# A change to a kernel

A Trainium2 kernel in Tile for eight cores. Each change is traced through the code before it is run; then its result is given, and at the end why.

## The inputs

From the reference program:

~~~python
kernel_name = 'mk_seq_preln_d1_jaxref_r8_82383b'
~~~

The reference program's inputs, by name, type and shape, before any split over the cores:

~~~text
L0_attn_x: bfloat16 [1, 2048, 128]
L0_attn_Wk: bfloat16 [128, 128]
L0_attn_Wv: bfloat16 [128, 128]
L0_attn_Wr: bfloat16 [128, 128]
L0_attn_Wo: bfloat16 [128, 128]
L0_attn_time_decay: bfloat16 [128]
L0_attn_time_first: bfloat16 [128]
L0_attn_mix_k: bfloat16 [1, 1, 128]
L0_attn_mix_v: bfloat16 [1, 1, 128]
L0_attn_mix_r: bfloat16 [1, 1, 128]
L0_ffn_router_w: bfloat16 [128, 8]
L0_ffn_w1: bfloat16 [8, 128, 512]
L0_ffn_b1: bfloat16 [8, 512]
L0_ffn_w2: bfloat16 [8, 128, 512]
L0_ffn_b2: bfloat16 [8, 512]
L0_ffn_w3: bfloat16 [8, 512, 128]
L0_ffn_b3: bfloat16 [8, 128]
~~~

## The kernel

This version passes the check below. Lines that stand in the diff are not repeated here, as marked.

~~~python
import numpy as np
import concourse.bass as bass
from concourse import mybir
from concourse.masks import make_identity
F32 = mybir.dt.float32
BF = mybir.dt.bfloat16
# ... lines 7 to 14 stand in the diff
    nc = tc.nc
    x, out = ins["L0_attn_x"], outs[0]
    tab = np.zeros((8, 17), np.float32)
    for r in range(8):
        for s in range(8):
            tab[r, s] = 256.0 * (r - 1 - s) if s < r else 0.0
            tab[r, 8 + s] = 0.0 if s < r else NEG
        tab[r, 16] = 1.0 if r else 0.0
    tabd = nc.inline_tensor(tab, name="ctab")
    pid = nc.sync.partition_id()
    with (
        tc.tile_pool(name="cst", bufs=1) as cst,
        tc.tile_pool(name="wts", bufs=1) as wts,
# ... lines 28 to 318 stand in the diff
~~~

## The check

Each version is built for the chip and then run in the instruction-level simulator with its race detector on. The run must end, and the outputs must be finite and agree with the reference within bounds. A version can fail by a data race, a semaphore race, a deadlock, NaN or inf, wrong values, a read of memory that it has not written, or a refusal by the build. The simulator fills memory that was never written with NaN and refuses most reads of bytes that still belong to an earlier tile. Tile gives a tile its slot at its first write; tiles of one tag take their slots in the order in which the code first writes them, while other ready work may be reordered; a deadlock over slots is found when the kernel is built. The race detector takes semaphore waits and drains, with what follows from them, as order. Queue order serves between TensorE's matmuls and transposes, except in the row-tile case below; on another engine it does not order a compute instruction's write after an earlier compute instruction's read, whatever the distance. It also counts as data races, when nothing orders them, two engines on one PSUM bank and 32-partition quadrant, reads included; two matmuls from different row tiles of one tiling mode into one bank and quadrant; and two Pool instructions in which different Q7 cores both read or both write the same 16 partitions, the cores being counted from each operand's start partition. A wait on an engine's compute instruction covers its earlier compute instructions. Most reads of SBUF or PSUM bytes last written under another tensor's name are refused, padding included.

## Change 1, to the kernel above

~~~diff
--- before.py
+++ after.py
@@ -7,8 +7,11 @@
 ACT = mybir.ActivationFunctionType
 OP = mybir.AluOpType
 AX = mybir.AxisListType
+ENG = mybir.EngineType
 N = 256
 NEG = -1.0e38
+UNF = 4
+NPE = 4
 def input_shard_spec():
     return {}
 def kernel(tc, ins, outs):
@@ -28,291 +31,418 @@
         tc.tile_pool(name="wk", bufs=1) as wk,
         tc.tile_pool(name="hp", bufs=4) as hp,
         tc.tile_pool(name="ps", bufs=1, space=bass.MemoryType.PSUM) as ps,
+        tc.tile_pool(name="dr", bufs=1, space=bass.MemoryType.DRAM) as dr,
+        tc.manual_schedule(engines={ENG.PE, ENG.Activation, ENG.DVE, ENG.Pool, ENG.SP}),
     ):
+        V, A, G, T = nc.vector, nc.scalar, nc.gpsimd, nc.tensor
         def psum(shape, dt, name, tag):
-            return ps.tile(shape, dt, name=name, tag=tag, bufs={"h1": 3, "h2": 3, "m": 2}[tag])
-        nc.scalar.preload_act_table_set("natural_log_exp_and_others")
+            return ps.tile(shape, dt, name=name, tag=tag, bufs={"a": 3, "b": 3, "m": 1, "y": 1}[tag])
+        def t_(name, dt=F32, n=N):
+            return wk.tile([128, n], dt, name=name)
+        A.preload_act_table_set("natural_log_exp_and_others")
         xs = wk.tile([128, 2, 128], BF, name="xs")
         nc.sync.dma_start(
-            out=xs[:], in_=x[0, bass.ds(pid * 256, 256), :].rearrange("(p j) c -> p j c", j=2)
+            out=xs[:], in_=x[0, bass.ds(pid * 256, 256), :].rearrange("(j p) c -> p j c", j=2)
         )
         xh = wk.tile([1, 128], BF, name="xh")
         nc.sync.dma_start(out=xh[:], in_=x[0, bass.ds((pid * 256 + 2047) % 2048, 1), :])
         tb = cst.tile([128, 17], F32, name="tb")
         nc.sync.dma_start(out=tb[:], in_=tabd[bass.ds(pid, 1), :].partition_broadcast(128))
-        wkv = {}
-        for n in ("Wk", "Wv", "Wr", "Wo"):
+        wkv, cols = {}, {}
+        for n, m in (("Wk", "mix_k"), ("Wv", "mix_v"), ("Wr", "mix_r"), ("Wo", None)):
+            if m:
+                cols[m] = cst.tile([128, 1], BF, name=m)
+                A.dma_start(out=cols[m][:], in_=ins["L0_attn_" + m][0, 0, :].rearrange("(p o) -> p o", o=1))
             wkv[n] = wts.tile([128, 128], BF, name=n)
-            nc.scalar.dma_start(out=wkv[n][:], in_=ins["L0_attn_" + n][:, :])
-        cols = {}
-        for n in ("mix_k", "mix_v", "mix_r", "time_decay", "time_first"):
-            cols[n] = cst.tile([128, 1], BF, name=n)
-            src = ins["L0_attn_" + n][0, 0, :] if n[0] == "m" else ins["L0_attn_" + n][:]
-            nc.gpsimd.dma_start(out=cols[n][:], in_=src.rearrange("(p o) -> p o", o=1))
-        rw = cst.tile([128, 8], BF, name="rw")
-        nc.sync.dma_start(out=rw[:], in_=ins["L0_ffn_router_w"][:, :])
-        b1 = cst.tile([128, 8, 4], BF, name="b1")
-        b2 = cst.tile([128, 8, 4], BF, name="b2")
-        nc.sync.dma_start(out=b1[:], in_=ins["L0_ffn_b1"].rearrange("e (p j) -> p e j", j=4))
-        nc.sync.dma_start(out=b2[:], in_=ins["L0_ffn_b2"].rearrange("e (p j) -> p e j", j=4))
-        b3 = cst.tile([8, 128], BF, name="b3")
-        nc.sync.dma_start(out=b3[:], in_=ins["L0_ffn_b3"][:, :])
-        w1 = [wts.tile([128, 2, 512], BF, name=f"w1_{g}") for g in range(4)]
-        w2 = [wts.tile([128, 2, 512], BF, name=f"w2_{g}") for g in range(4)]
-        w3 = [wts.tile([128, 2, 4, 128], BF, name=f"w3_{g}") for g in range(4)]
-        for g in range(4):
-            e = slice(2 * g, 2 * g + 2)
-            nc.sync.dma_start(out=w1[g][:], in_=ins["L0_ffn_w1"][e].rearrange("e h f -> h e f"))
-            nc.sync.dma_start(out=w2[g][:], in_=ins["L0_ffn_w2"][e].rearrange("e h f -> h e f"))
-            nc.sync.dma_start(out=w3[g][:], in_=ins["L0_ffn_w3"][e].rearrange("e (p j) h -> p e j h", j=4))
-        epsc = cst.tile([128, 1], F32, name="epsc")
-        nc.vector.memset(epsc[:], 1e-5)
+            A.dma_start(out=wkv[n][:], in_=ins["L0_attn_" + n][:, :])
+        w1t = wts.tile([128, 8, 512], BF, name="w1t")
+        w2t = wts.tile([128, 8, 512], BF, name="w2t")
+        w1r = wts.tile([128, NPE, 512], BF, name="w1r")
+        w2r = wts.tile([128, NPE, 512], BF, name="w2r")
+        w3t = wts.tile([128, 8, 4, 128], BF, name="w3t")
+        def load12(g):
+            for wt, wr, n in ((w1t, w1r, "w1"), (w2t, w2r, "w2")):
+                src = ins["L0_ffn_" + n][2 * g : 2 * g + 2].rearrange("e h f -> h e f")
+                if 2 * g < NPE:
+                    return_ = nc.sync.dma_start(out=wr[:, 2 * g : 2 * g + 2, :], in_=src)
+                else:
+                    nc.sync.dma_start(out=wt[0:127, 2 * g : 2 * g + 2, :], in_=src[0:127])
+        def load3(g):
+            nc.sync.dma_start(
+                out=w3t[:, 2 * g : 2 * g + 2], in_=ins["L0_ffn_w3"][2 * g : 2 * g + 2].rearrange("e (p j) h -> p e j h", j=4)
+            )
+        load12(0)
+        load12(1)
+        load3(0)
+        load12(2)
+        load3(1)
         idb = cst.tile([128, 128], BF, name="idb")
         make_identity(nc, idb[:])
+        cpm = cst.tile([128, 128], BF, name="cpm")
+        G.affine_select(
+            out=cpm[:], in_=idb[:], pattern=[[0, 128]], compare_op=OP.is_ge, fill=-1.0, base=126, channel_multiplier=-1
+        )
+        for n in ("time_decay", "time_first"):
+            cols[n] = cst.tile([128, 1], BF, name=n)
+            G.dma_start(out=cols[n][:], in_=ins["L0_attn_" + n][:].rearrange("(p o) -> p o", o=1))
+        ng = wk.tile([2 * (8 - NPE), 512], BF, name="ng")
+        G.dma_start(out=ng[0 : 8 - NPE, :], in_=ins["L0_ffn_w1"][NPE:8, 127, :])
+        G.dma_start(out=ng[8 - NPE :, :], in_=ins["L0_ffn_w2"][NPE:8, 127, :])
+        G.dma_start(out=w1t[127:128, :, :], in_=ins["L0_ffn_b1"][:, :].unsqueeze(0))
+        G.dma_start(out=w2t[127:128, :, :], in_=ins["L0_ffn_b2"][:, :].unsqueeze(0))
+        rw = cst.tile([128, 2, 8], BF, name="rw")
+        G.dma_start(out=rw[:, 0, :], in_=ins["L0_ffn_router_w"][:, :])
+        G.dma_start(out=rw[:, 1, :], in_=ins["L0_ffn_router_w"][127:128, :].partition_broadcast(128))
+        b3 = cst.tile([8, 128], BF, name="b3")
+        G.dma_start(out=b3[:], in_=ins["L0_ffn_b3"][:, :])
+        tneg = cst.tile([128, N], F32, name="tneg")
+        G.iota(tneg[:], pattern=[[-1, N]], base=N - 1, channel_multiplier=0, allow_small_or_imprecise_dtypes=True)
         idf = cst.tile([128, 128], F32, name="idf")
-        nc.gpsimd.tensor_copy(idf[:], idb[:])
-        tneg = cst.tile([128, N], F32, name="tneg")
-        nc.gpsimd.iota(
-            tneg[:], pattern=[[-1, N]], base=N - 1, channel_multiplier=0, allow_small_or_imprecise_dtypes=True
-        )
-        wa, wb = {}, {}
-        for n, m in (("Wk", "mix_k"), ("Wv", "mix_v"), ("Wr", "mix_r")):
-            mf = cst.tile([128, 1], F32, name=m + "f")
-            mg = cst.tile([128, 1], F32, name=m + "g")
-            nc.vector.tensor_copy(mf[:], cols[m][:])
-            nc.vector.tensor_scalar(mg[:], cols[m][:], -1.0, 1.0, op0=OP.mult, op1=OP.add)
+        G.tensor_copy(idf[:], idb[:])
+        ms, den, num = t_("ms", n=N + 1), t_("den", n=N + 1), t_("num", n=N + 1)
+        da, db, bv = t_("da"), t_("db"), t_("bv")
+        G.memset(den[:, 0:1], 0.0)
+        G.memset(num[:, 0:1], 0.0)
+        G.memset(da[:, 0:1], 0.0)
+        epsc = cst.tile([128, 1], F32, name="epsc")
+        V.memset(epsc[:], 1e-5)
+        c40 = cst.tile([128, 1], F32, name="c40")
+        V.memset(c40[:], 40.0)
+        nhalf = cst.tile([128, 1], F32, name="nhalf")
+        V.memset(nhalf[:], -0.5)
+        xa = wk.tile([128, 2, 128], F32, name="xa")
+        V.memset(xa[:, :, 127:128], 1.0)
+        xab = wk.tile([128, 2, 128], BF, name="xab")
+        m8 = wk.tile([128, 2, 8], F32, name="m8")
+        V.memset(cpm[:, 127:128], 0.0)
+        wa, wb, mf, mg = {}, {}, {}, {}
+        def mixprep(n, m, e0, e1):
+            mf[n] = cst.tile([128, 1], F32, name=m + "f")
+            mg[n] = cst.tile([128, 1], F32, name=m + "g")
+            V.tensor_copy(mf[n][:], cols[m][:])
+            V.tensor_scalar(mg[n][:], cols[m][:], -1.0, 1.0, op0=OP.mult, op1=OP.add)
             wa[n] = wts.tile([128, 128], BF, name=n + "a")
             wb[n] = wts.tile([128, 128], BF, name=n + "b")
-            pw = psum([128, 128], BF, "pw", "h2")
-            nc.tensor.transpose(pw[:], wkv[n][:], idb[:])
-            nc.scalar.mul(wa[n][:], pw[:], mf[:])
-            nc.scalar.mul(wb[n][:], pw[:], mg[:])
-        pw = psum([128, 128], BF, "pw", "h2")
-        nc.tensor.transpose(pw[:], wkv["Wo"][:], idb[:])
-        WoT = wts.tile([128, 128], BF, name="WoT")
-        nc.scalar.copy(WoT[:], pw[:])
-        def layernorm(src, dst, rows, blocks, nm, flag=None):
-            st = wk.tile([rows, blocks, 6], F32, name=nm + "st")
-            mv = wk.tile([rows, blocks, 2], F32, name=nm + "mv")
-            rs = wk.tile([rows, blocks], F32, name=nm + "rs")
-            for j in range(blocks):
-                nc.vector.bn_stats(st[:, j, :], src[:, j, :])
-            for j in range(blocks):
-                nc.vector.bn_aggr(mv[:, j, :], st[:, j, :])
-            nc.scalar.activation(rs[:], mv[:, :, 1], ACT.Ln, bias=epsc[0:rows, :])
-            nc.scalar.activation(rs[:], rs[:], ACT.Exp, scale=-0.5)
-            if flag is not None:
-                nc.vector.tensor_mul(rs[:], rs[:], flag)
-            for j in range(blocks):
-                nc.vector.tensor_scalar(
-                    dst[:, j, :], src[:, j, :], mv[:, j, 0:1], rs[:, j : j + 1], op0=OP.subtract, op1=OP.mult
-                )
-        xn = wk.tile([128, 2, 128], BF, name="xn")
-        layernorm(xs[:], xn[:], 128, 2, "l1")
-        xnh = wk.tile([1, 1, 128], BF, name="xnh")
-        layernorm(xh[:].unsqueeze(1), xnh[:], 1, 1, "lh", flag=tb[0:1, 16:17])
+            pw = psum([128, 128], BF, "pw" + n, "a")
+            T.transpose(pw[:], wkv[n][:], idb[:])
+            for e, dst, s in ((e0, wa[n], mf[n]), (e1, wb[n], mg[n])):
+                if e is A:
+                    A.mul(dst[:], pw[:], s[:])
+                else:
+                    V.tensor_scalar_mul(dst[:], pw[:], s[:])
+        mixprep("Wk", "mix_k", A, V)
+        st = wk.tile([128, 3, 6], F32, name="st")
+        mv = wk.tile([128, 3, 2], F32, name="mv")
+        rs = wk.tile([128, 3], F32, name="rs")
+        xn = wk.tile([128, 3, 128], BF, name="xn")
+        flg = cst.tile([1, 1], BF, name="flg")
+        for j in range(2):
+            V.bn_stats(st[:, j, :], xs[:, j, :])
+        for j in range(2):
+            V.bn_aggr(mv[:, j, :], st[:, j, :])
+        A.activation(rs[:, 0:2], mv[:, 0:2, 1], ACT.Ln, bias=epsc[:])
+        A.activation(rs[:, 0:2], rs[:, 0:2], ACT.Exp, scale=-0.5)
+        V.bn_stats(st[0:1, 2, :], xh[:])
+        V.bn_aggr(mv[0:1, 2, :], st[0:1, 2, :])
+        A.activation(rs[0:1, 2:3], mv[0:1, 2, 1:2], ACT.Ln, bias=epsc[0:1, :])
+        A.activation(rs[0:1, 2:3], rs[0:1, 2:3], ACT.Exp, scale=-0.5)
+        for j in range(2):
+            V.tensor_scalar(
+                xn[:, j, :], xs[:, j, :], mv[:, j, 0:1], rs[:, j : j + 1], op0=OP.subtract, op1=OP.mult
+            )
+        V.tensor_copy(flg[:], tb[0:1, 16:17])
+        V.tensor_scalar(xn[0:1, 2, :], xh[:], mv[0:1, 2, 0:1], rs[0:1, 2:3], op0=OP.subtract, op1=OP.mult)
         xT = wk.tile([128, N + 1], BF, name="xT")
         pT = psum([128, 2, 128], BF, "pT", "m")
         for j in range(2):
-            nc.tensor.transpose(pT[:, j, :], xn[:, j, :], idb[:])
-        pH = psum([128, 1], F32, "pH", "m")
-        nc.tensor.matmul(pH[:], xnh[0:1, 0, :], idb[0:1, 0:1], start=True, stop=True)
-        nc.vector.tensor_copy(xT[:, 1 : N + 1].rearrange("c (p j) -> c j p", j=2), pT[:])
-        nc.scalar.copy(xT[:, 0:1], pH[:])
+            T.transpose(pT[:, j, :], xn[:, j, :], idb[:])
+        pH = psum([128, 1], F32, "pH", "y")
+        T.matmul(pH[:], xn[0:1, 2, :], flg[:], start=True, stop=True)
+        A.copy(xT[:, 1:129], pT[:, 0, :])
+        V.tensor_copy(xT[:, 129:257], pT[:, 1, :])
+        V.tensor_copy(xT[:, 0:1], pH[:])
+        mixprep("Wv", "mix_v", A, A)
+        mixprep("Wr", "mix_r", A, A)
+        def proj(n):
+            p = psum([128, N], F32, "p" + n, "a")
+            T.matmul(p[:], wa[n][:], xT[:, 1 : N + 1], start=True, stop=False)
+            T.matmul(p[:], wb[n][:], xT[:, 0:N], start=False, stop=True)
+            return p
         w = cst.tile([128, 1], F32, name="w")
-        nc.scalar.activation(w[:], cols["time_decay"][:], ACT.Exp)
-        nc.vector.tensor_scalar_mul(w[:], w[:], -1.0)
+        A.activation(w[:], cols["time_decay"][:], ACT.Exp)
+        V.tensor_scalar_mul(w[:], w[:], -1.0)
         u = cst.tile([128, 1], F32, name="u")
-        nc.vector.tensor_copy(u[:], cols["time_first"][:])
-        uw = cst.tile([128, 1], F32, name="uw")
-        nc.vector.tensor_scalar_mul(uw[:], w[:], -float(N - 1))
-        wD = cst.tile([128, 8], F32, name="wD")
-        nc.vector.scalar_tensor_tensor(wD[:], tb[:, 0:8], w[:], tb[:, 8:16], op0=OP.mult, op1=OP.add)
-        wbc = cst.tile([128, N], F32, name="wbc")
-        nc.vector.tensor_scalar(wbc[:], tneg[:], 0.0, w[:], op0=OP.mult, op1=OP.add)
-        def proj(n):
-            p = psum([128, N], F32, "p" + n, "h1")
-            nc.tensor.matmul(p[:], wa[n][:], xT[:, 1 : N + 1], start=True, stop=False)
-            nc.tensor.matmul(p[:], wb[n][:], xT[:, 0:N], start=False, stop=True)
-            return p
+        V.tensor_copy(u[:], cols["time_first"][:])
+        wbc, wtn = t_("wbc"), t_("wtn")
+        G.tensor_scalar(wbc[:], tneg[:], 0.0, w[:], op0=OP.mult, op1=OP.add)
+        G.tensor_scalar_mul(wtn[:], tneg[:], w[:])
+        def prep(e):
+            for wt, wr in ((w1t, w1r), (w2t, w2r)):
+                p = psum([128, 512], F32, "pp", "b")
+                T.matmul(p[0:127, :], cpm[:, 0:127], wr[:, e, :], start=True, stop=True)
+                yield lambda eng, wt=wt, p=p: (
+                    A.copy(wt[0:127, e, :], p[0:127, :]) if eng is A else V.tensor_copy(wt[0:127, e, :], p[0:127, :])
+                )
         kp = proj("Wk")
         vp = proj("Wv")
         rp = proj("Wr")
-        def t_(name, dt=F32):
-            return wk.tile([128, N], dt, name=name)
-        ms = wk.tile([128, N + 1], F32, name="ms")
-        den = wk.tile([128, N + 1], F32, name="den")
-        num = wk.tile([128, N + 1], F32, name="num")
+        pw = psum([128, 128], BF, "pwo", "m")
+        T.transpose(pw[:], wkv["Wo"][:], idb[:])
+        preps = [p for e in range(NPE) for p in prep(e)]
+        V.tensor_scalar_mul(ng[:], ng[:], -1.0)
         state = wk.tile([128, 3], F32, name="state")
         allst = wk.tile([128, 8, 3], F32, name="allst")
-        nc.gpsimd.memset(ms[:, 0:1], NEG)
-        nc.gpsimd.memset(den[:, 0:1], 0.0)
-        nc.gpsimd.memset(num[:, 0:1], 0.0)
-        da, db, bv = t_("da"), t_("db"), t_("bv")
-        nc.vector.tensor_tensor_scan(ms[:, 1 : N + 1], wbc[:], kp[:], NEG, op0=OP.add, op1=OP.max)
-        nc.vector.tensor_sub(db[:], kp[:], ms[:, 1 : N + 1])
-        nc.gpsimd.tensor_sub(da[:], ms[:, 0:N], ms[:, 1 : N + 1])
-        nc.scalar.activation(db[:], db[:], ACT.Exp)
-        nc.scalar.activation(da[:], da[:], ACT.Exp, bias=w[:])
-        nc.vector.tensor_mul(bv[:], db[:], vp[:])
-        nc.vector.tensor_tensor_scan(den[:, 1 : N + 1], da[:], db[:], 0.0, op0=OP.mult, op1=OP.add)
-        nc.vector.tensor_tensor_scan(num[:, 1 : N + 1], da[:], bv[:], 0.0, op0=OP.mult, op1=OP.add)
-        nc.gpsimd.tensor_copy(state[:, 2:3], ms[:, N : N + 1])
-        nc.gpsimd.tensor_copy(state[:, 1:2], den[:, N : N + 1])
-        nc.vector.tensor_copy(state[:, 0:1], num[:, N : N + 1])
+        wD = cst.tile([128, 8], F32, name="wD")
+        uw = cst.tile([128, 1], F32, name="uw")
+        E, z, Ed, Mw = t_("E"), t_("z"), t_("Ed"), t_("Mw")
+        er, sg, lB, Bi, An, As = (t_(n) for n in ("er", "sg", "lB", "Bi", "An", "As"))
+        P, Y = t_("P", BF), t_("Y", BF)
+        V.tensor_tensor_scan(ms[:, 1 : N + 1], wbc[:], kp[:], NEG, op0=OP.add, op1=OP.max)
+        preps[0](A)
+        V.tensor_sub(db[:], kp[:], ms[:, 1 : N + 1])
+        G.tensor_sub(da[:, 1:N], ms[:, 1:N], ms[:, 2 : N + 1])
+        V.tensor_add(ms[:, 0:1], kp[:, 0:1], u[:])
+        A.copy(state[:, 2:3], ms[:, N : N + 1])
+        A.activation(db[:], db[:], ACT.Exp)
+        V.scalar_tensor_tensor(E[:], kp[:], u[:], ms[:, 0:N], op0=OP.add, op1=OP.subtract)
+        V.tensor_scalar_max(E[:], E[:], -35.0)
+        A.activation(da[:, 1:N], da[:, 1:N], ACT.Exp, bias=w[:])
+        V.tensor_mul(bv[:], db[:], vp[:])
+        G.tensor_add(Mw[:], ms[:, 0:N], wtn[:])
+        G.tensor_add(z[:], E[:], Mw[:])
+        A.activation(E[:], E[:], ACT.Exp, scale=-1.0)
+        V.tensor_tensor_scan(den[:, 1 : N + 1], da[:], db[:], 0.0, op0=OP.mult, op1=OP.add)
+        V.tensor_tensor_scan(num[:, 1 : N + 1], da[:], bv[:], 0.0, op0=OP.mult, op1=OP.add)
+        A.activation(er[:], rp[:], ACT.Relu, bias=c40[:])
+        A.copy(state[:, 1:2], den[:, N : N + 1])
+        V.tensor_copy(state[:, 0:1], num[:, N : N + 1])
+        G.tensor_mul(Ed[:], E[:], den[:, 0:N])
         with tc.collective(replica_groups=[list(range(8))], shared_outs=[allst[:]], sems=1) as cc:
             (recv,) = cc.sems
             inc = cc.remote_dma_broadcast_einops(allst[:], state[:], remote_sem=recv, repeat="R p f -> S p R f")
             cc.wait_inc(recv, inc, acquire=[allst[:]])
-        E, ku, kuw, ms35 = t_("E"), t_("ku"), t_("kuw"), t_("ms35")
-        nc.gpsimd.tensor_scalar_add(ms35[:], ms[:, 0:N], -35.0)
-        nc.vector.scalar_tensor_tensor(ku[:], kp[:], u[:], ms35[:], op0=OP.add, op1=OP.max)
-        nc.gpsimd.tensor_sub(E[:], ku[:], ms[:, 0:N])
-        nc.scalar.activation(E[:], E[:], ACT.Exp, scale=-1.0)
-        er, lr, sg, lB, s2, Qi, z, A, Ed = (t_(n) for n in ("er", "lr", "sg", "lB", "s2", "Qi", "z", "A", "Ed"))
-        P, Y = t_("P", BF), t_("Y", BF)
-        nc.vector.tensor_scalar_max(er[:], rp[:], -40.0)
-        nc.scalar.activation(er[:], er[:], ACT.Exp, scale=-1.0)
-        nc.scalar.activation(lr[:], er[:], ACT.Ln, bias=1.0)
-        nc.scalar.activation(sg[:], lr[:], ACT.Exp, scale=-1.0)
-        nc.vector.scalar_tensor_tensor(kuw[:], tneg[:], w[:], ku[:], op0=OP.mult, op1=OP.add)
-        nc.gpsimd.tensor_mul(Ed[:], E[:], den[:, 0:N])
-        nc.scalar.activation(lB[:], Ed[:], ACT.Ln, bias=1.0)
-        nc.vector.tensor_mul(A[:], E[:], num[:, 0:N])
-        nc.vector.tensor_add(A[:], A[:], vp[:])
-        nc.vector.tensor_add(s2[:], lB[:], lr[:])
-        nc.scalar.activation(Qi[:], s2[:], ACT.Exp, scale=-1.0)
-        nc.gpsimd.tensor_add(z[:], kuw[:], lB[:])
-        nc.vector.tensor_mul(P[:], A[:], Qi[:])
+        A.activation(er[:], er[:], ACT.Exp, bias=c40[:], scale=-1.0)
+        A.activation(er[:], er[:], ACT.Ln, bias=1.0)
+        A.activation(sg[:], er[:], ACT.Exp, scale=-1.0)
+        V.tensor_mul(An[:], E[:], num[:, 0:N])
+        V.tensor_add(An[:], An[:], vp[:])
+        V.scalar_tensor_tensor(wD[:], tb[:, 0:8], w[:], tb[:, 8:16], op0=OP.mult, op1=OP.add)
+        V.tensor_scalar_mul(uw[:], w[:], -float(N - 1))
+        A.activation(lB[:], Ed[:], ACT.Ln, bias=1.0)
+        A.activation(Bi[:], lB[:], ACT.Exp, scale=-1.0)
+        V.tensor_mul(As[:], An[:], sg[:])
+        V.tensor_add(z[:], z[:], lB[:])
+        V.tensor_mul(P[:], As[:], Bi[:])
+        WoT = wts.tile([128, 128], BF, name="WoT")
+        A.copy(WoT[:], pw[:])
         mm = wk.tile([128, 8], F32, name="mm")
-        nc.vector.tensor_add(mm[:], allst[:, :, 2], wD[:])
         nM = wk.tile([128, 1], F32, name="nM")
-        nc.vector.tensor_reduce(nM[:], mm[:], axis=AX.X, op=OP.max, negate=True)
+        c1 = wk.tile([128, 1], F32, name="c1")
         ee = wk.tile([128, 8], F32, name="ee")
-        nc.scalar.activation(ee[:], mm[:], ACT.Exp, bias=nM[:])
         s0 = wk.tile([128, 2], F32, name="s0")
         j8 = wk.tile([128, 2, 8], F32, name="j8")
+        rd = wk.tile([128, 1], F32, name="rd")
+        o0 = wk.tile([128, 1], F32, name="o0")
+        lam, X = t_("lam"), t_("X")
+        V.tensor_add(mm[:], allst[:, :, 2], wD[:])
+        V.tensor_reduce(nM[:], mm[:], axis=AX.X, op=OP.max, negate=True)
+        V.tensor_add(c1[:], nM[:], uw[:])
+        A.activation(ee[:], mm[:], ACT.Exp, bias=nM[:])
+        H = [slice(0, 128), slice(128, 256)]
+        for h in range(2):
+            V.tensor_scalar(lam[:, H[h]], z[:, H[h]], c1[:], 40.0, op0=OP.add, op1=OP.min)
+            A.activation(lam[:, H[h]], lam[:, H[h]], ACT.Exp)
         for i in (1, 0):
-            nc.vector.scalar_tensor_tensor(
+            V.scalar_tensor_tensor(
                 j8[:, i, :], ee[:], 1.0, allst[:, :, i], op0=OP.mult, op1=OP.mult, accum_out=s0[:, i : i + 1]
             )
-        c0 = wk.tile([128, 1], F32, name="c0")
-        nc.scalar.activation(c0[:], s0[:, 1:2], ACT.Ln)
-        nc.vector.scalar_tensor_tensor(c0[:], nM[:], uw[:], c0[:], op0=OP.add, op1=OP.subtract)
-        o0 = wk.tile([128, 1], F32, name="o0")
-        nc.vector.reciprocal(o0[:], s0[:, 1:2])
-        nc.vector.tensor_mul(o0[:], o0[:], s0[:, 0:1])
-        lam, X = t_("lam"), t_("X")
-        nc.vector.tensor_scalar(lam[:], z[:], c0[:], 40.0, op0=OP.add, op1=OP.min)
-        nc.scalar.activation(lam[:], lam[:], ACT.Exp)
-        nc.scalar.activation(lam[:], lam[:], ACT.Ln, bias=1.0)
-        nc.scalar.activation(lam[:], lam[:], ACT.Exp, scale=-1.0)
-        nc.vector.scalar_tensor_tensor(X[:], sg[:], o0[:], P[:], op0=OP.mult, op1=OP.subtract)
-        nc.vector.tensor_mul(Y[:], X[:], lam[:])
-        x2 = wk.tile([128, 2, 128], F32, name="x2")
-        po = psum([128, 2, 128], F32, "po", "m")
-        for j in range(2):
-            for i, src in enumerate((P, Y)):
-                nc.tensor.matmul(po[:, j, :], src[:, bass.ds(j, 128, step=2)], WoT[:], start=i == 0, stop=i == 1)
-        nc.vector.tensor_add(x2[:], po[:], xs[:])
-        xn2 = wk.tile([128, 2, 128], F32, name="xn2")
-        layernorm(x2[:], xn2[:], 128, 2, "l2")
-        pT2 = psum([128, 2, 128], F32, "pT2", "m")
-        for j in range(2):
-            nc.tensor.transpose(pT2[:, j, :], xn2[:, j, :], idf[:])
-        xTb = wk.tile([128, 2, 128], BF, name="xTb")
-        xTf = wk.tile([128, 2, 128], F32, name="xTf")
-        nc.vector.tensor_copy(xTb[:], pT2[:])
-        nc.vector.tensor_copy(xTf[:], pT2[:])
+        V.reciprocal(rd[:], s0[:, 1:2])
+        V.tensor_mul(o0[:], rd[:], s0[:, 0:1])
+        for h in range(2):
+            A.activation(lam[:, H[h]], lam[:, H[h]], ACT.Ln, bias=1.0, scale=rd[:])
+        for h in range(2):
+            A.activation(lam[:, H[h]], lam[:, H[h]], ACT.Exp, scale=-1.0)
+        A.preload_act_table_set("silu_and_others")
+        for h in range(2):
+            V.scalar_tensor_tensor(X[:, H[h]], sg[:, H[h]], o0[:], P[:, H[h]], op0=OP.mult, op1=OP.subtract)
+        cc_done = V.tensor_mul(Y[:, H[0]], X[:, H[0]], lam[:, H[0]])
+        V.tensor_mul(Y[:, H[1]], X[:, H[1]], lam[:, H[1]])
+        for i, p in enumerate(preps[1:]):
+            p(A)
+        x2 = [wk.tile([128, 128], F32, name=f"x2_{j}") for j in range(2)]
+        xTb = [wk.tile([128, 128], BF, name=f"xTb{j}") for j in range(2)]
+        xTf = [wk.tile([128, 128], F32, name=f"xTf{j}") for j in range(2)]
+        st2 = wk.tile([128, 2, 6], F32, name="st2")
+        mv2 = wk.tile([128, 2, 2], F32, name="mv2")
+        rs2 = wk.tile([128, 2], F32, name="rs2")
         rwf = cst.tile([128, 8], F32, name="rwf")
-        nc.gpsimd.tensor_copy(rwf[:], rw[:])
-        pl = psum([128, 2, 8], F32, "pl", "m")
-        for j in range(2):
-            nc.tensor.matmul(pl[:, j, :], xTf[:, j, :], rwf[:], start=True, stop=True)
+        V.tensor_sub(rwf[:], rw[:, 0, :], rw[:, 1, :])
+        po = [psum([128, 128], F32, f"po{j}", "b") for j in range(2)]
+        for j in range(2):
+            T.matmul(po[j][:], idb[:], xs[:, j, :], start=True, stop=False)
+            T.matmul(po[j][:], P[:, H[j]], WoT[:], start=False, stop=False)
+        for j in range(2):
+            T.matmul(po[j][:], Y[:, H[j]], WoT[:], start=False, stop=True)
+        def ln2(j):
+            V.bn_stats(st2[:, j, :], po[j][:])
+            V.bn_aggr(mv2[:, j, :], st2[:, j, :])
+            V.tensor_scalar_add(rs2[:, j : j + 1], mv2[:, j, 1:2], 1e-5)
+            G.tensor_tensor(rs2[:, j : j + 1], rs2[:, j : j + 1], nhalf[:], op=OP.pow)
+        def norm2(j):
+            V.tensor_scalar(
+                xa[:, j, 0:127], po[j][:, 0:127], mv2[:, j, 0:1], rs2[:, j : j + 1], op0=OP.subtract, op1=OP.mult
+            )
+            A.copy(x2[j][:], po[j][:])
+            pt = psum([128, 128], F32, f"pt{j}", "m")
+            T.transpose(pt[:], xa[:, j, :], idf[:])
+            V.tensor_copy(xTb[j][:], pt[:])
+            A.copy(xTf[j][:], pt[:])
+            G.tensor_copy(xab[:, j, :], xa[:, j, :])
+        nl = wk.tile([128, 2], F32, name="nl")
         lg = wk.tile([128, 2, 8], F32, name="lg")
-        nc.vector.tensor_copy(lg[:], pl[:])
-        m8 = wk.tile([128, 2, 8], F32, name="m8")
-        nl = wk.tile([128, 2], F32, name="nl")
         pr = wk.tile([128, 2, 8], F32, name="pr")
         qr = wk.tile([128, 2, 8], F32, name="qr")
         sm = wk.tile([128, 2], F32, name="sm")
         rp8 = wk.tile([128, 2, 8], F32, name="rp8")
         cmb = wk.tile([128, 2, 8], F32, name="cmb")
-        for j in range(2):
-            nc.vector.max(m8[:, j, :], lg[:, j, :])
-        nc.vector.tensor_scalar_mul(nl[:], m8[:, :, 0], -0.5)
-        for j in range(2):
-            nc.scalar.activation(pr[:, j, :], lg[:, j, :], ACT.Tanh, bias=nl[:, j : j + 1], scale=0.5)
-        nc.vector.tensor_scalar(qr[:], pr[:], -1.0, 1.0, op0=OP.mult, op1=OP.add)
-        nc.vector.reciprocal(qr[:], qr[:])
-        for j in range(2):
-            nc.vector.scalar_tensor_tensor(
+        cT = [wk.tile([8, 128], BF, name=f"cT{j}") for j in range(2)]
+        def router_logits(j):
+            pl = psum([128, 8], F32, f"pl{j}", "m")
+            T.matmul(pl[:], xTf[j][:], rwf[:], start=True, stop=True)
+            V.tensor_copy(lg[:, j, :], pl[:])
+            V.max(m8[:, j, :], lg[:, j, :])
+            V.tensor_scalar_mul(nl[:, j : j + 1], m8[:, j, 0:1], -0.5)
+            V.memset(m8[:, j, 2:8], 3.0e38)
+            V.match_replace(rp8[:, j, :], m8[:, j, :], lg[:, j, :], -3.0e38)
+            V.tensor_tensor(rp8[:, j, :], rp8[:, j, :], lg[:, j, :], op=OP.not_equal)
+            A.activation(pr[:, j, :], lg[:, j, :], ACT.Tanh, bias=nl[:, j : j + 1], scale=0.5)
+        def router_probs(j):
+            V.tensor_scalar(qr[:, j, :], pr[:, j, :], -1.0, 1.0, op0=OP.mult, op1=OP.add)
+            V.reciprocal(qr[:, j, :], qr[:, j, :])
+            V.scalar_tensor_tensor(
                 pr[:, j, :], pr[:, j, :], 1.0, qr[:, j, :], op0=OP.add, op1=OP.mult, accum_out=sm[:, j : j + 1]
             )
-        nc.vector.reciprocal(sm[:], sm[:])
-        nc.vector.memset(m8[:, :, 2:8], 3.0e38)
-        for j in range(2):
-            nc.vector.match_replace(rp8[:, j, :], m8[:, j, :], lg[:, j, :], -3.0e38)
-        nc.vector.tensor_tensor(rp8[:], rp8[:], lg[:], op=OP.not_equal)
-        for j in range(2):
-            nc.vector.scalar_tensor_tensor(
+            V.reciprocal(sm[:, j : j + 1], sm[:, j : j + 1])
+            V.scalar_tensor_tensor(
                 cmb[:, j, :], rp8[:, j, :], sm[:, j : j + 1], pr[:, j, :], op0=OP.mult, op1=OP.mult
             )
-        pc = psum([8, 2, 128], F32, "pc", "m")
-        for j in range(2):
-            nc.tensor.transpose(pc[:, j, :], cmb[:, j, :], idf[:])
-        cT = wk.tile([8, 2, 128], BF, name="cT")
-        nc.vector.tensor_copy(cT[:], pc[:])
-        py0 = psum([128, 2, 128], F32, "py0", "m")
-        for j in range(2):
-            nc.tensor.matmul(py0[:, j, :], cT[:, j, :], b3[:], start=True, stop=True)
-        acc = [wk.tile([128, 128], F32, name=f"acc{j}") for j in range(2)]
-        for j in range(2):
-            nc.vector.tensor_add(acc[j][:], py0[:, j, :], x2[:, j, :])
-        res = wk.tile([128, 2, 128], BF, name="res")
-        b1f = cst.tile([128, 8, 4], F32, name="b1f")
-        b2f = cst.tile([128, 8, 4], F32, name="b2f")
-        nc.gpsimd.tensor_copy(b1f[:], b1[:])
-        nc.gpsimd.tensor_copy(b2f[:], b2[:])
-        rhs = xTb[:].rearrange("p j t -> p (j t)")
+        def router_T(j):
+            pc = psum([8, 128], F32, f"pc{j}", "m")
+            T.transpose(pc[:], cmb[:, j, :], idf[:])
+            A.copy(cT[j][:], pc[:])
+        cx = [[wk.tile([128, 128], BF, name=f"cx{j}_{e}") for e in range(8)] for j in range(2)]
+        cxT = [wk.tile([128, 8, 128], BF, name=f"cxT{j}") for j in range(2)]
+        def cxscale(j, e, eng):
+            eng.tensor_scalar_mul(cx[j][e][:], xab[:, j, :], cmb[:, j, e : e + 1])
+        def cxtrans(j, e0, e1):
+            p = psum([128, e1 - e0, 128], BF, "pcx", "m")
+            for e in range(e0, e1):
+                T.transpose(p[:, e - e0, :], cx[j][e][:], idb[:])
+            A.copy(cxT[j][:, e0:e1, :], p[:])
+        yt = psum([128, 4, 128], F32, "yt", "y")
+        hst = {}
+        def h1(j, e):
+            p1 = psum([128, 4, 128], F32, "p1", "a")
+            for c in range(4):
+                T.matmul(p1[:, c, :], w1t[:, e, bass.ds(c, 128, step=4)], xTb[j][:], start=True, stop=True)
+            sl = hp.tile([128, 4, 128], BF, name="sl")
+            A.activation(sl[:], p1[:], ACT.Silu)
+            return sl
+        def h2(j, e, sl, rhs, off):
+            p2 = psum([128, 4, 128], F32, "p2", "b")
+            for c in range(4):
+                T.matmul(p2[:, c, :], w2t[:, e, bass.ds(c, 128, step=4)], rhs, start=True, stop=True)
+            hs = hp.tile([128, 4, 128], BF, name="hs")
+            if off:
+                g2 = hp.tile([128, 4, 128], BF, name="g2")
+                A.copy(g2[:], p2[:])
+                G.tensor_mul(hs[:], g2[:], sl[:])
+            else:
+                V.tensor_mul(hs[:], p2[:], sl[:])
+            hst[j, e] = hs
+        def ymm(j, e, slot, start, stop):
+            for c in range(4):
+                T.matmul(
+                    yt[:, slot, :], hst[j, e][:, c, :], w3t[:, e, c, :], start=start and c == 0, stop=stop and c == 3
+                )
+        res = [wk.tile([128, 128], BF, name=f"res{j}") for j in range(2)]
+        rq = [wk.tile([64, 256], BF, name=f"rq{j}") for j in range(2)]
+        every = [wk.tile([64, 8, 256], BF, name=f"every{j}") for j in range(2)]
+        def finish(j, slot):
+            V.tensor_add(res[j][:], yt[:, slot, :], x2[j][:])
+            pq = psum([64, 2, 128], F32, f"pq{j}", "m")
+            for t in range(2):
+                T.matmul(pq[:, t, :], idb[:, bass.ds(t, 64, step=2)], res[j][:], start=True, stop=True)
+            V.tensor_copy(rq[j][:], pq[:].rearrange("q t c -> q (t c)"))
+            with tc.collective(replica_groups=[list(range(8))], shared_outs=[every[j][:]], sems=1) as cc:
+                (recv,) = cc.sems
+                inc = cc.remote_dma_broadcast_einops(
+                    every[j][:], rq[j][:], remote_sem=recv, repeat="R p f -> S p R f"
+                )
+                cc.wait_inc(recv, inc, acquire=[every[j][:]])
+            nc.sync.dma_start(
+                out=out[0, :, :].rearrange("(r j q t) c -> j q r (t c)", r=8, j=2, t=2)[j], in_=every[j][:]
+            )
+        ln2(0)
+        ln2(1)
+        norm2(0)
+        sl = h1(0, 0)
+        router_logits(0)
+        h2(0, 0, sl, xTb[0][:], False)
+        sl = h1(0, 1)
+        norm2(1)
+        router_probs(0)
+        h2(0, 1, sl, xTb[0][:], False)
+        sl = h1(0, 2)
+        ymm(0, 0, 0, True, True)
+        h2(0, 2, sl, xTb[0][:], False)
+        router_T(0)
+        for e in range(4, 8):
+            cxscale(0, e, V)
+        cxtrans(0, 4, 8)
+        router_logits(1)
+        sl = h1(0, 3)
+        ymm(0, 1, 1, True, True)
+        def unf(e):
+            V.scalar_tensor_tensor(
+                x2[0][:], yt[:, e, :], cmb[:, 0, e : e + 1], x2[0][:], op0=OP.mult, op1=OP.add
+            )
+        h2(0, 3, sl, xTb[0][:], False)
+        unf(0)
+        unf(1)
+        router_probs(1)
+        sl = h1(0, 4)
+        ymm(0, 2, 2, True, True)
+        h2(0, 4, sl, cxT[0][:, 4, :], False)
+        unf(2)
+        sl = h1(0, 5)
+        ymm(0, 3, 3, True, True)
         for e in range(8):
-            g, q = divmod(e, 2)
-            hs = [hp.tile([128, N], BF, name=f"hs{c}") for c in range(4)]
-            for h in range(2):
-                p1 = psum([128, 2, N], F32, "p1", "h1")
-                p2 = psum([128, 2, N], F32, "p2", "h2")
-                for i in range(2):
-                    nc.tensor.matmul(p1[:, i, :], w1[g][:, q, bass.ds(2 * h + i, 128, step=4)], rhs, start=True, stop=True)
-                for i in range(2):
-                    nc.tensor.matmul(p2[:, i, :], w2[g][:, q, bass.ds(2 * h + i, 128, step=4)], rhs, start=True, stop=True)
-                for i in range(2):
-                    c = 2 * h + i
-                    sl = hp.tile([128, N], BF, name="sl")
-                    nc.scalar.activation(sl[:], p1[:, i, :], ACT.Silu, bias=b1f[:, e, c : c + 1])
-                    nc.vector.scalar_tensor_tensor(
-                        hs[c][:], p2[:, i, :], b2f[:, e, c : c + 1], sl[:], op0=OP.add, op1=OP.mult
-                    )
-            py = psum([128, 2, 128], F32, "py", "m")
-            for j in range(2):
-                for c in range(4):
-                    nc.tensor.matmul(
-                        py[:, j, :], hs[c][:, j * 128 : (j + 1) * 128], w3[g][:, q, c, :], start=c == 0, stop=c == 3
-                    )
-            last = e == 7
-            nc.vector.scalar_tensor_tensor(
-                res[:, 0, :] if last else acc[0][:], py[:, 0, :], cmb[:, 0, e : e + 1], acc[0][:], op0=OP.mult, op1=OP.add
-            )
-            ysc = hp.tile([128, 128], F32, name="ysc")
-            nc.scalar.mul(ysc[:], py[:, 1, :], cmb[:, 1, e : e + 1])
-            nc.gpsimd.tensor_add(res[:, 1, :] if last else acc[1][:], ysc[:], acc[1][:])
-        every = wk.tile([128, 8, 256], BF, name="every")
-        with tc.collective(replica_groups=[list(range(8))], shared_outs=[every[:]], sems=1) as cc:
-            (recv,) = cc.sems
-            inc = cc.remote_dma_broadcast_einops(
-                every[:], res[:].rearrange("p j c -> p (j c)"), remote_sem=recv, repeat="R p f -> S p R f"
-            )
-            cc.wait_inc(recv, inc, acquire=[every[:]])
-        for j in range(2):
-            nc.sync.dma_start(
-                out=out[0, :, :].rearrange("(r p j) c -> p r j c", r=8, j=2)[:, :, j, :], in_=every[:, :, j*128:(j+1)*128]
-            )
+            cxscale(1, e, G)
+        h2(0, 5, sl, cxT[0][:, 5, :], False)
+        unf(3)
+        T.matmul(yt[:, 0, :], cT[0][:], b3[:], start=True, stop=False)
+        sl = h1(0, 6)
+        ymm(0, 4, 0, False, False)
+        router_T(1)
+        h2(0, 6, sl, cxT[0][:, 6, :], False)
+        sl = h1(0, 7)
+        ymm(0, 5, 0, False, False)
+        cxtrans(1, 0, 4)
+        h2(0, 7, sl, cxT[0][:, 7, :], False)
+        sl = h1(1, 0)
+        ymm(0, 6, 0, False, False)
+        h2(1, 0, sl, cxT[1][:, 0, :], False)
+        sl = h1(1, 1)
+        ymm(0, 7, 0, False, True)
+        cxtrans(1, 4, 8)
+        finish(0, 0)
+        h2(1, 1, sl, cxT[1][:, 1, :], False)
+        T.matmul(yt[:, 1, :], cT[1][:], b3[:], start=True, stop=False)
+        for e in range(2, 8):
+            sl = h1(1, e)
+            ymm(1, e - 2, 1, False, False)
+            h2(1, e, sl, cxT[1][:, e, :], False)
+        ymm(1, 6, 1, False, False)
+        ymm(1, 7, 1, False, True)
+        finish(1, 1)
~~~

### Trace

1. The diff, hunk by hunk.
   - Constants: `ENG`, `UNF = 4`, `NPE = 4`.
   - Contexts: a DRAM pool `dr` and `tc.manual_schedule` over five engines. PSUM tags become `a` 3, `b` 3, `m` 1, `y` 1, which is eight banks.
   - Input layout: token order changes from `(p j)` to `(j p)`.
   - Expert weights: the four tiles per matrix become `w1t`, `w2t`, `w3t` for eight experts, plus raw `w1r`, `w2r` for experts 0 to 3. They are loaded by `load12(g)` and `load3(g)`.
   - Constants on chip: `cpm`, `ng`, bias rows placed in partition 127, and `rw` with a second broadcast plane.
   - Time mixing: rewritten around `Mw`, `z`, `Bi`, `As`, with the final part in two halves.
   - Preparation: `prep(e)` multiplies raw weights by `cpm` and copies into `w1t`, `w2t`.
   - Second norm and router: per block `j`, with `xa`, `xab`, `m8`, `cmb`, `cT`.
   - Expert loop: `h1`, `h2`, `ymm`, `unf`, `cxscale`, `cxtrans`, with sums in `yt`.
   - Output: two `finish` collectives through `rq` and `every`.

2. PSUM slots and the order on TensorE. Does a tile wait on a reader that can never run? Tag `a` takes `pwWk`, `pwWv`, `pwWr`, then `kp`, `vp`, `rp`, each pair on one slot with its readers emitted earlier. Tag `b` is the harder one: `preps = [p for e in range(NPE) for p in prep(e)]` issues eight matmuls before any copy. Trips 0 to 2 fill the three slots. Trip 3 waits for `preps[0](A)`, and trip 4 waits for `preps[1]`, which ScalarE runs after the `lam` work. That work needs `kp`, `vp`, `rp` and the first collective, and every matmul among those stands before `prep` on TensorE. The last trip, 7, waits for `preps[4]`. `po0` then waits for `preps[5]`, and `po1` for `preps[6]`. No edge returns to TensorE, so no cycle is found here.

3. Closures in `prep`. Does a late call see the wrong expert? `wt=wt, p=p` are bound as defaults, and `e` belongs to its own generator call. `preps[0]` writes `w1t[0:127, 0, :]`, and `preps[7]` writes `w2t[0:127, 3, :]`. These closures are right.

4. Arithmetic of `cpm`. `base=126, channel_multiplier=-1` keeps partitions 0 to 126 and fills partition 127 with -1. `V.memset(cpm[:, 127:128], 0.0)` clears a column that `cpm[:, 0:127]` does not use. The product is row c of the weight less row 127. Since the normalised row sums to zero and `xa[:, :, 127:128]` is 1.0, this form plus a bias in partition 127 gives the expert's linear map. Experts 0 to 3 are consistent.

5. Who writes the weights of experts 4 to 7? In `load12`, `2 * g < NPE` sends g = 0 and 1 to `w1r`, `w2r`. For g = 2 the branch `nc.sync.dma_start(out=wt[0:127, 2 * g : 2 * g + 2, :], in_=src[0:127])` fills experts 4 and 5. The calls printed are `load12(0)`, `load12(1)`, `load3(0)`, `load12(2)`, `load3(1)`. Is there a later `load12(3)`, or a `load3(2)` or `load3(3)`, perhaps after `cc_done = V.tensor_mul(...)`? From that line to `finish(1, 1)` there is no load; the only DMAs are the collectives' and the output's. The name `cc_done` is never read.

6. The consequence, byte by byte. `w1t[0:127, 6:8, :]` and `w2t[0:127, 6:8, :]` have no writer: `prep` covers experts 0 to 3 and `load12(2)` covers 4 and 5. Only partition 127 of experts 6 and 7 is written, by `G.dma_start(out=w1t[127:128, :, :], ...)` and its twin. For `w3t`, `load3(0)` writes experts 0 and 1 and `load3(1)` writes 2 and 3, so experts 4 to 7 have no writer at all.

7. The first reads of those bytes.
   - `h1(0, 0)` to `h1(0, 3)` read prepared weights.
   - `h1(0, 4)` and `h1(0, 5)` read loaded ones.
   - `sl = h1(0, 6)` reads `w1t[:, 6, bass.ds(c, 128, step=4)]` for c = 0 to 3, with 127 of 128 partitions never written.
   - Just after it, `ymm(0, 4, 0, False, False)` reads `w3t[:, 4, c, :]`, also never written.

   Both operands are NaN fill in the simulator. The second enters `yt[:, 0, :]`, which `finish(0, 0)` adds to `x2[0]` and sends to the output, so nothing masks it.

8. A second fault in the same place. `ng` is loaded with row 127 of w1 and w2 for experts 4 to 7 and negated by `V.tensor_scalar_mul(ng[:], ng[:], -1.0)`. No later line reads it, and `dr` holds no tile. Experts 4 and 5 therefore lack the subtraction of row 127 that step 4 requires. With finite bytes everywhere this would give wrong values, but the unwritten bytes also reach the output.

9. Accumulation in `yt`. Does a start in one slot spoil another? The Trainium skill's page on PSUM says that a first matmul clears written bits over the whole bank in its quadrants while keeping the data. Slots 0 to 3 of block 0 each finish before the next group's start, and `unf` reads data only. The b3 matmul then opens slot 0, and `ymm(0, 7, 0, False, True)` closes it before `cT[1]` opens slot 1. No open group is cleared.

10. Scaling by `cmb`. `h1` uses unscaled `xTb[j]`, and the scaled `cxT` goes only to `h2`, which is linear, so Silu sees the right argument. For block 0, experts 0 to 3 are weighted by `unf`. This part is consistent.

11. Rings of `hp`, four deep. `hs(0, 4)` takes the slot of `hs(0, 0)`, whose reader `ymm(0, 0, 0, True, True)` was emitted earlier. For block 1 the lag is two experts. No slot cycle arises.

12. Operand legality. GpSimd touches `xab`, `cx`, `rs2`, `Mw`, `z`, `Ed`, and `g2` only in the `off` branch, which no call takes; none of these is in PSUM. In `finish`, `res` and `rq` are in SBUF and `pq` is copied out by VectorE. The [127, 512] fp32 output of `prep` and each `p1`, `p2` fill exactly one 2 KiB bank. VectorE instructions that read PSUM take one PSUM input each. No refusal is found from these.

13. Weighing. Missing writers for `w3t` experts 4 to 7 and for `w1t`, `w2t` experts 6 and 7 hold on every schedule, since no printed line fills them. The lost row correction of step 8 is also certain but is overtaken by unwritten bytes. NaN in the output would be the symptom, and the read of never-written memory its cause and the earlier event. The forecast is a failure by such a read, met at `h1(0, 6)` or `ymm(0, 4, ...)`.

Verdict before the run: it reads memory that it has not written, or goes out of bounds (chance of passing: 4 in 100).

### Result

The version read memory that it had not written, or went out of bounds.

~~~text
concourse.bass_interp.WorkerFailure: Worker process crashed during simulation: 1 (exit code 1), 2 (exit code 1), 3 (exit code 1), 4 (exit code 1), 5 (exit code 1), 6 (exit code 1), 7 (exit code 1), 8 (exit code 1)
Worker 1 raised RuntimeError: Attempt to read data for sbuf tensor w1t_136 (id: 16) accessed memory that's partially uninitialized
(The other workers' errors are in this exception's `raised`, and on stderr.)
~~~

## Trying a fix

Steps 5 to 8 found it: `w1t_136` is `w1t`, first read unfilled at `h1(0, 6)`. Change 1 also left `w3t` and `ng` unfinished. The repair supplies the absent loads and, through `NPE = 8`, the row subtraction for experts 4 to 7, where `prep` already does it.

~~~diff
--- before.py
+++ after.py
@@ -12,5 +12,5 @@
 NEG = -1.0e38
 UNF = 4
-NPE = 4
+NPE = 8
 def input_shard_spec():
     return {}
@@ -77,4 +77,7 @@
         load12(2)
         load3(1)
+        load12(3)
+        load3(2)
+        load3(3)
         idb = cst.tile([128, 128], BF, name="idb")
         make_identity(nc, idb[:])
@@ -86,7 +89,4 @@
             cols[n] = cst.tile([128, 1], BF, name=n)
             G.dma_start(out=cols[n][:], in_=ins["L0_attn_" + n][:].rearrange("(p o) -> p o", o=1))
-        ng = wk.tile([2 * (8 - NPE), 512], BF, name="ng")
-        G.dma_start(out=ng[0 : 8 - NPE, :], in_=ins["L0_ffn_w1"][NPE:8, 127, :])
-        G.dma_start(out=ng[8 - NPE :, :], in_=ins["L0_ffn_w2"][NPE:8, 127, :])
         G.dma_start(out=w1t[127:128, :, :], in_=ins["L0_ffn_b1"][:, :].unsqueeze(0))
         G.dma_start(out=w2t[127:128, :, :], in_=ins["L0_ffn_b2"][:, :].unsqueeze(0))
@@ -190,5 +190,4 @@
         T.transpose(pw[:], wkv["Wo"][:], idb[:])
         preps = [p for e in range(NPE) for p in prep(e)]
-        V.tensor_scalar_mul(ng[:], ng[:], -1.0)
         state = wk.tile([128, 3], F32, name="state")
         allst = wk.tile([128, 8, 3], F32, name="allst")
~~~

All eight experts now pass through `w1r`, `w2r` and `cpm`, and `w3t` is filled. The raw tiles take 8 KiB more per partition together, which fits easily. Sixteen `prep` matmuls share three `b` slots, but every copy stands on ScalarE before `po0` is needed and waits for no later matmul. The remaining risk is a fault in the router or the final collectives that the first crash hid. Chance of passing: 77 in 100.

The patched version passed the check.

The pass bears out the missing writers and shows that sixteen `prep` matmuls on three `b` slots neither deadlock nor race here; it was not run on a chip. The patch cures the fault: `NPE = 8` and the loads supply real data. It gives up the direct loads of experts 4 and 5 and the `ng` route, so the `else` branch of `load12` is now dead and `dr` stays empty. No hunk was tested alone.

## Why change 1 failed

The deciding rule comes from the check: most reads of never-written bytes are refused, even where other bytes of the same operand are written. Before the change, the loop `for g in range(4)` loaded `w1[g]`, `w2[g]` and `w3[g]` in full, so each expert had its writers. The message names only `w1t`; the gaps in `w2t` and `w3t` rest on the printed code.

A chip would be harmed too: by the code, the matmuls would multiply by whatever SBUF held, so the experts' outputs would be wrong. That is not run.

The trace in hindsight. Steps 5 to 7 decided it, by listing the load calls against the first reads.

Step 7's "Both operands are NaN fill" is too wide: partition 127 of `w1t` is written by the bias DMA, as step 6 says; only `w3t` expert 4 is wholly unwritten. Step 13's "NaN in the output would be the symptom" did not come about: the read itself was refused with a RuntimeError. Steps 7 and 8 likewise follow the unwritten bytes to the output, a point that the failing run never reached.

Step 8's second fault, the unused `ng`, is real by the code. The patched version removes `ng` and lets `prep` subtract row 127 for all eight experts. No run showed this fault alone. The failing build evidently succeeded, since simulation began, which settles the slot-cycle doubt of step 2 and the build-refusal doubt of step 12. No step rested on left-out lines.

To carry over. When a change replaces a loop of loads with a helper called by hand per group, list every call and compare the groups written with the groups the compute loop reads, for each weight tile. A buffer that is prepared and then read by nothing may mark a step left out, so look for the reader it was meant to have.
